# A change to a kernel

A Trainium2 kernel in raw Bass. Each change is traced through the code before it is run; then its result is given, and at the end why.

## The inputs

From the reference program:

~~~python
kernel_name = 'mk_flamingo_gated_d1_seqx_r4_1e13eb'
~~~

The reference program's inputs, by name, type and shape:

~~~text
x: float32 [2, 1024, 256]
ctx_1024: float32 [2, 77, 256]
g_xattn: float32 [1]
g_ffn: float32 [1]
L0_xattn_Wq: float32 [256, 512]
L0_xattn_Wk: float32 [256, 512]
L0_xattn_Wv: float32 [256, 512]
L0_xattn_Wo: float32 [512, 256]
L0_xattn_bo: float32 [256]
L0_ffn_w1: float32 [1024, 256]
L0_ffn_b1: float32 [1024]
L0_ffn_w2: float32 [256, 1024]
L0_ffn_b2: float32 [256]
~~~

## The kernel

This version passes the check below.

~~~python
from contextlib import ExitStack
import concourse.bass as bass
from concourse import mybir
ALU = mybir.AluOpType
ACT = mybir.ActivationFunctionType
AX = mybir.AxisListType
F32 = mybir.dt.float32
BF16 = mybir.dt.bfloat16
F32R = mybir.dt.float32r
I8 = mybir.dt.int8
P = 128
B, N, D = 2, 1024, 256
M = 77
H, HD = 8, 64
INNER = H * HD
F = 1024
DK = D // P
PAIRS = H // 2
HALF = H // 2 * M
HM = H * M
MP = 2 * M
MW = 80
VW = 2 * MW
HMP = H * MW
MC = HMP // P
FC = F // P
TB = N // P
TILES = B * TB
TP = TILES // 2
SCALE = float(HD) ** -0.5
EPS = 1e-5
AQ, WQ = 16.0, 64.0
WARM = (5, 2)
FIRST_OF = (0, 2, 4, 8, 12)
assert M < MW and HMP % P == 0 and VW % 32 == 0
U_PIECES = ((0, 0, 128, 0, 0),
            (1, 0, 32, 0, 128), (1, 32, 32, 1, 0), (1, 64, 64, 1, 32),
            (2, 0, 64, 1, 96), (2, 64, 64, 2, 0),
            (3, 0, 64, 2, 64), (3, 64, 32, 2, 128), (3, 96, 32, 3, 0),
            (4, 0, 128, 3, 32))
PARTS = ((0, 0), (0, 1), (1, 0))
def flamingo_kernel(nc, x, ctx_in, g_xattn, g_ffn, wq, wk, wv, wo, bo, w1, b1, w2, b2, out):
    x_v = x.rearrange("b (p t) d -> p b t d", p=P)
    out_v = out.rearrange("b (p t) d -> p b t d", p=P)
    with ExitStack() as stack:
        def sb(name, shape, dt=F32):
            return stack.enter_context(nc.sbuf_tensor(name, shape, dt))
        def ps(name, shape):
            return stack.enter_context(nc.psum_tensor(name, shape, F32))
        def sem(name):
            return stack.enter_context(nc.semaphore(name))
        x_sb = sb("x_sb", [P, TILES, D])
        ctx_sb = sb("ctx_sb", [M, B, D])
        wq_sb = sb("wq_sb", [P, DK, INNER])
        wk_sb = sb("wk_sb", [P, DK, INNER])
        wv_sb = sb("wv_sb", [P, DK, INNER])
        wo_sb = sb("wo_sb", [P, PAIRS, D])
        w1_sb = sb("w1_sb", [P, FC, D])
        w2_sb = sb("w2_sb", [P, DK, F])
        bo_pad = sb("bo_pad", [P, D])
        g_sb = sb("g_sb", [P, 2])
        b1_sb = sb("b1_sb", [P, FC])
        b2_sb = sb("b2_sb", [P, D])
        ident = sb("ident", [P, P])
        ident_b = sb("ident_b", [P, P], BF16)
        bo_at = sb("bo_at", [P, P])
        warm = sb("warm", [P, 512], BF16)
        mhalf = sb("mhalf", [P, 4])
        ctxT = sb("ctxT", [P, DK, MP])
        wqT = sb("wqT", [P, PAIRS, D])
        kz = sb("kz", [P, B, PAIRS, MP])
        vz = sb("vz", [P, B, PAIRS, VW])
        a_sb = sb("a_sb", [P, 2, B, DK, HM], F32R)
        u_sb = sb("u_sb", [P, 2, B * MC, D], F32R)
        full = sb("full", [P, HM])
        w1q = sb("w1q", [P, FC, D], I8)
        w2q = sb("w2q", [P, DK, F], I8)
        w1T = sb("w1T", [P, DK, F], BF16)
        w2T = sb("w2T", [P, FC, D], BF16)
        b1q = sb("b1q", [P, FC], I8)
        b1z = sb("b1z", [P, FC])
        b2q = sb("b2q", [P, D], I8)
        b2_gated = sb("b2_gated", [P, D])
        tg = sb("tg", [P, 2])
        st1 = sb("st1", [P, TILES, 6])
        mv1 = sb("mv1", [P, TILES, 2])
        ve1 = sb("ve1", [P, TILES])
        nm1 = sb("nm1", [P, TILES])
        rstd1 = sb("rstd1", [P, TILES])
        xn = sb("xn", [P, 2, D])
        xT = sb("xT", [P, 2, 2, DK, P], F32R)
        mx = sb("mx", [P, 2, H])
        probs = sb("probs", [P, 2, HMP])
        den = sb("den", [P, 2, H])
        rden = sb("rden", [P, 2, H])
        pT = sb("pT", [P, 2, 2, HMP], F32R)
        st2 = sb("st2", [P, 2, 6])
        mv2 = sb("mv2", [P, 2, 2])
        ve2 = sb("ve2", [P, 2, 1])
        rstd2 = sb("rstd2", [P, 2, 1])
        nm2 = sb("nm2", [P, 2, 1])
        yq = sb("yq", [P, 2, D], I8)
        x2T = sb("x2T", [P, TP, DK, 2, P], BF16)
        hid_q = sb("hid_q", [P, 4, 512], I8)
        hid = sb("hid", [P, TP, FC, 2, P], BF16)
        sc_ps = ps("sc_ps", [P, 2, 512])
        tr_ps = ps("tr_ps", [P, 1024])
        h_ps = ps("h_ps", [P, 2, 512])
        of_ps = ps("of_ps", [P, 2, 512])
        pT_ps = tr_ps[:, 0:HMP]
        xT_ps = tr_ps[:, HMP:HMP + D]
        attn_ps = of_ps[:, 0, 0:D]
        yT_ps = of_ps[:, 0, D:D + P // 2]
        ffn_ps = of_ps[:, 1, 0:D]
        wT_ps = of_ps[:, 1, :]
        tr_banks = tr_ps[:, :].rearrange("p (a m) -> p a m", a=2)
        sc_v = sc_ps[:, :, 0:HALF].rearrange("p a (h m) -> p a h m", m=M)
        yT_last = {TILES - 2: sc_ps[:, 0, 0:P // 2], TILES - 1: sc_ps[:, 1, 0:P // 2]}
        ffn_last = {TILES - 5: of_ps[:, 0, 0:D], TILES - 4: tr_ps[:, 0:D], TILES - 3: tr_ps[:, 512:512 + D],
                    TILES - 2: sc_ps[:, 0, 0:D], TILES - 1: sc_ps[:, 1, 0:D]}
        def yT_of(T):
            return yT_last[T] if T in yT_last else yT_ps
        def ffn_of(T):
            return ffn_last[T] if T in ffn_last else ffn_ps
        def head_blocks(z, j, q):
            at = q * (z.shape[3] // 2)
            return z[HD * q:HD * q + HD, :, 2 * j:2 * j + 2, at:at + M].rearrange("p b c m -> p c b m")
        def probs_v(T):
            return probs[:, T % 2, :].rearrange("p (h m) -> p h m", m=MW)[:, :, 0:M]
        def pair_bank(j, q):
            return tr_ps[HD * q:HD * q + HD, 512 * j:512 * j + 2 * MP].rearrange("p (c b m) -> p c b m", c=2, b=B)
        a_banks = {(0, 0): sc_ps[:, :, 0:HALF], (0, 1): of_ps[:, :, 0:HALF],
                   (1, 0): h_ps[:, :, 0:HALF], (1, 1): h_ps[:, :, 0:HALF]}
        def a_of(b, c, part):
            return a_sb[:, part, b, c, :].rearrange("p (a m) -> p a m", a=2)
        def u_of(b, n, part):
            return u_sb[:, part, MC * b + 2 * n:MC * b + min(2 * n + 2, MC), :].rearrange("p c n -> p (c n)")
        u_banks = {(0, 0): h_ps[:, 0, :], (0, 1): h_ps[:, 1, :], (0, 2): ffn_ps,
                   (1, 0): h_ps[:, 0, :], (1, 1): h_ps[:, 1, :], (1, 2): ffn_ps}
        x_in = [sem(f"x_in{j}") for j in range(4)]
        ctx_in_sb = sem("ctx_in_sb")
        wk_in, wq_in, wv_in, wo_in, w1_in, w2_in = (sem(n) for n in ("wk_in", "wq_in", "wv_in", "wo_in", "w1_in", "w2_in"))
        g_in, bo_in, b1_in, b2_in = sem("g_in"), sem("bo_in"), sem("b1_in"), sem("b2_in")
        warm_set, zeroed, ident_set, consts, kz_zero, vz_zero, pad_set = (sem(n) for n in (
            "warm_set", "zeroed", "ident_set", "consts", "kz_zero", "vz_zero", "pad_set"))
        ctxT_psum, ctxT_ready = sem("ctxT_psum"), sem("ctxT_ready")
        k_psum, k01_ready, k23_ready = sem("k_psum"), sem("k01_ready"), sem("k23_ready")
        wqT_psum, wqT_ready = sem("wqT_psum"), sem("wqT_ready")
        a_psum, a_high, a_ready = sem("a_psum"), sem("a_high"), sem("a_ready")
        v_psum, v01_ready, v23_ready = sem("v_psum"), sem("v01_ready"), sem("v23_ready")
        u_psum, u_high, u_ready = sem("u_psum"), sem("u_high"), sem("u_ready")
        tg_ready = sem("tg_ready")
        w1_rounded, w2_rounded, wT_psum, w1T_ready, w2T_ready = (sem(n) for n in (
            "w1_rounded", "w2_rounded", "wT_psum", "w1T_ready", "w2T_ready"))
        b1_step, b1_ready, b2_step, b2_ready = sem("b1_step"), sem("b1_ready"), sem("b2_step"), sem("b2_ready")
        st1_done, mv1_ready, ve1_ready, rstd1_ready = (sem(n) for n in (
            "st1_done", "mv1_ready", "ve1_ready", "rstd1_ready"))
        copied, copied_low = sem("copied"), sem("copied_low")
        xn_ready, xT_psum, xT_high, xT_ready = sem("xn_ready"), sem("xT_psum"), sem("xT_high"), sem("xT_ready")
        scores_ready, max_ready, centered, exp_done = sem("scores_ready"), sem("max_ready"), sem("centered"), sem("exp_done")
        den_ready, rden_ready, probs_ready = sem("den_ready"), sem("rden_ready"), sem("probs_ready")
        pT_psum, pT_high, pT_low = sem("pT_psum"), sem("pT_high"), sem("pT_low")
        attn_psum, x1_ready = sem("attn_psum"), sem("x1_ready")
        st2_done, mv2_ready, ve2_ready, rstd2_ready = (sem(n) for n in (
            "st2_done", "mv2_ready", "ve2_ready", "rstd2_ready"))
        yq_ready, yT_psum, x2T_ready = sem("yq_ready"), sem("yT_psum"), sem("x2T_ready")
        hid_psum, hid_rounded, hid_last, hid_ready = sem("hid_psum"), sem("hid_rounded"), sem("hid_last"), sem("hid_ready")
        bias_added = sem("bias_added")
        ffn_psum, result_ready, stored = sem("ffn_psum"), sem("result_ready"), sem("stored")
        block = stack.enter_context(nc.Block())
        def live(T):
            return 0 <= T < TILES
        @block.sync
        def _(sp):
            sp.dma_start(ctx_sb[:, :, :], ctx_in.rearrange("b m d -> m b d")).then_inc(ctx_in_sb, 16)
            sp.dma_start(wk_sb[:, :, :], wk.rearrange("(c p) n -> p c n", p=P)).then_inc(wk_in, 16)
            sp.dma_start(wq_sb[:, :, :], wq.rearrange("(c p) n -> p c n", p=P)).then_inc(wq_in, 16)
            sp.dma_start(x_sb[:, 0:2, :], x_v[:, 0, 0:2, :]).then_inc(x_in[0], 16)
            sp.dma_start(wv_sb[:, :, :], wv.rearrange("(c p) n -> p c n", p=P)).then_inc(wv_in, 16)
            sp.dma_start(x_sb[:, 2:4, :], x_v[:, 0, 2:4, :]).then_inc(x_in[1], 16)
            sp.dma_start(wo_sb[:, :, :], wo.rearrange("(c p) n -> p c n", p=P)).then_inc(wo_in, 16)
            sp.dma_start(g_sb[:, 0:1], g_xattn.rearrange("(a n) -> a n", a=1).to_broadcast([P, 1])).then_inc(g_in, 16)
            sp.dma_start(g_sb[:, 1:2], g_ffn.rearrange("(a n) -> a n", a=1).to_broadcast([P, 1])).then_inc(g_in, 16)
            sp.dma_start(b1_sb[:, :].rearrange("p (q e) -> p q e", e=2),
                         b1.rearrange("(q p e) -> p q e", p=P, e=2)).then_inc(b1_in, 16)
            sp.dma_start(b2_sb[:, :], b2.rearrange("(a n) -> a n", a=1).to_broadcast([P, D])).then_inc(b2_in, 16)
            sp.wait_ge(consts, 3)
            sp.dma_start(bo_pad[0:1, :], bo.rearrange("(a n) -> a n", a=1)).then_inc(bo_in, 16)
            sp.dma_start(x_sb[:, 4:8, :], x_v[:, 0, 4:8, :]).then_inc(x_in[2], 16)
            sp.dma_start(w1_sb[:, :, :].rearrange("p (q e) d -> p q e d", e=2),
                         w1.rearrange("(q p e) d -> p q e d", p=P, e=2)).then_inc(w1_in, 16)
            sp.dma_start(x_sb[:, 8:16, :], x_v[:, 1, :, :]).then_inc(x_in[3], 16)
            sp.dma_start(w2_sb[:, :, :], w2.rearrange("(c p) n -> p c n", p=P)).then_inc(w2_in, 16)
            for p in range(TP - 1):
                b, t = 2 * p // TB, 2 * p % TB
                sp.wait_ge(result_ready, 2 * p + 2)
                sp.dma_start(out_v[:, b, t:t + 2, :], x_sb[:, 2 * p:2 * p + 2, :]).then_inc(stored, 16)
            for T in range(TILES - 2, TILES):
                sp.wait_ge(result_ready, T + 1)
                sp.dma_start(out_v[:, T // TB, T % TB, :], x_sb[:, T, :]).then_inc(stored, 16)
            sp.wait_ge(stored, 16 * (TP + 1))
        @block.gpsimd
        def _(pool):
            nc.gpsimd.memset(ident[:, :], 0.0).then_inc(zeroed, 1)
            nc.gpsimd.memset(bo_at[:, :], 0.0).then_inc(zeroed, 1)
            pool.wait_ge(zeroed, 2)
            nc.gpsimd.affine_select(out=ident[:, :], in_=ident[:, :], compare_op=ALU.not_equal, fill=1.0, base=0,
                                    pattern=[[-1, P]], channel_multiplier=1).then_inc(ident_set, 1)
            pool.wait_ge(ident_set, 1)
            nc.gpsimd.tensor_copy(ident_b[:, :], ident[:, :]).then_inc(consts, 1)
            nc.gpsimd.memset(bo_at[0:1, M:M + 1], 1.0).then_inc(consts, 1)
            nc.gpsimd.memset(bo_pad[:, :], 0.0).then_inc(consts, 1)
            nc.gpsimd.memset(mhalf[:, :], -0.5).then_inc(consts, 1)
            def rstd_first(first, end):
                t = slice(first, end)
                pool.wait_ge(mv1_ready, end)
                if first == 0:
                    pool.wait_ge(consts, 4)
                nc.gpsimd.tensor_scalar(ve1[:, t], mv1[:, t, 1], EPS, 1.0, ALU.add, ALU.mult).then_inc(ve1_ready, 1)
                nc.gpsimd.tensor_scalar(nm1[:, t], mv1[:, t, 0], -1.0, 1.0, ALU.mult, ALU.mult).then_inc(ve1_ready, 1)
                pool.wait_ge(ve1_ready, 2 * len([T for T in FIRST_OF if T <= first]))
                nc.gpsimd.tensor_tensor(rstd1[:, t], ve1[:, t], mhalf[:, 0:end - first], ALU.pow).then_inc(rstd1_ready, end - first)
            def normalise_first(T):
                pool.wait_ge(rstd1_ready, T + 1)
                if T >= 2:
                    pool.wait_ge(xT_psum, T - 1)
                nc.gpsimd.tensor_scalar(xn[:, T % 2, :], x_sb[:, T, :], nm1[:, T:T + 1], rstd1[:, T:T + 1],
                                        ALU.add, ALU.mult).then_inc(xn_ready, 1)
            def softmax_scale(T):
                pool.wait_ge(rden_ready, T + 1)
                nc.gpsimd.tensor_tensor(probs_v(T), probs_v(T), rden[:, T % 2, :].unsqueeze(2).to_broadcast([P, H, M]),
                                        ALU.mult).then_inc(probs_ready, 1)
            def normalise_second(T):
                i = T % 2
                pool.wait_ge(mv2_ready, T + 1)
                nc.gpsimd.tensor_scalar(ve2[:, i, :], mv2[:, i, 1:2], EPS, 1.0 / (AQ * AQ), ALU.add, ALU.mult).then_inc(ve2_ready, 1)
                nc.gpsimd.tensor_scalar(nm2[:, i, :], mv2[:, i, 0:1], -1.0, 1.0, ALU.mult, ALU.mult).then_inc(ve2_ready, 1)
                pool.wait_ge(ve2_ready, 2 * T + 2)
                nc.gpsimd.tensor_tensor(rstd2[:, i, :], ve2[:, i, :], mhalf[:, 0:1], ALU.pow).then_inc(rstd2_ready, 1)
                pool.wait_ge(rstd2_ready, T + 1)
                if T >= 2:
                    pool.wait_ge(yT_psum, T - 1)
                nc.gpsimd.tensor_scalar(yq[:, i, :], x_sb[:, T, :], nm2[:, i, 0:1], rstd2[:, i, 0:1],
                                        ALU.add, ALU.mult).then_inc(yq_ready, 1)
            def a_low(c, n):
                pool.wait_ge(copied, n)
                nc.gpsimd.tensor_tensor(a_sb[:, 1, 1, c, :], full[:, :], a_sb[:, 0, 1, c, :].bitcast(F32),
                                        ALU.subtract).then_inc(copied_low, 1)
            def u_low(n):
                pool.wait_ge(copied, 3)
                nc.gpsimd.tensor_tensor(u_of(1, n, 1), full[:, 0:2 * D], u_of(1, n, 0).bitcast(F32),
                                        ALU.subtract).then_inc(copied_low, 1)
            def hidden_widen(k):
                p, half = k // 2, k % 2
                for n in range(2):
                    if k == FC * 2 - 1 and n == 1:
                        pool.wait_ge(hid_last, 1)
                    else:
                        pool.wait_ge(hid_rounded, 2 * k + n + 1)
                    c = 4 * half + 2 * n
                    nc.gpsimd.tensor_copy(hid[:, p, c:c + 2, :, :].rearrange("p c i r -> p (c i r)"),
                                          hid_q[:, (2 * k + n) % 4, :]).then_inc(hid_ready, 1)
            def hidden_bias():
                pool.wait_ge(b1_in, 16)
                nc.gpsimd.tensor_scalar(b1q[:, :], b1_sb[:, :], WQ, 1.0, ALU.mult, ALU.mult).then_inc(b1_step, 1)
                pool.wait_ge(b1_step, 1)
                nc.gpsimd.tensor_scalar(b1z[:, :], b1q[:, :], AQ / WQ, 1.0, ALU.mult, ALU.mult).then_inc(b1_ready, 1)
            def output_bias():
                pool.wait_ge(b2_in, 16)
                nc.gpsimd.tensor_scalar(b2q[:, :], b2_sb[:, :], WQ, 1.0, ALU.mult, ALU.mult).then_inc(b2_step, 1)
                pool.wait_ge(b2_step, 1)
                pool.wait_ge(tg_ready, 1)
                nc.gpsimd.tensor_scalar(b2_gated[:, :], b2q[:, :], 1.0 / WQ, tg[:, 1:2], ALU.mult, ALU.mult).then_inc(b2_ready, 1)
            def add_bias(T):
                if T == 0:
                    pool.wait_ge(b2_ready, 1)
                pool.wait_ge(yq_ready, T + 1)
                nc.gpsimd.tensor_tensor(x_sb[:, T, :], x_sb[:, T, :], b2_gated[:, :], ALU.add).then_inc(bias_added, 1)
            rstd_first(0, 2)
            normalise_first(0)
            normalise_first(1)
            rstd_first(2, 4)
            normalise_first(2)
            normalise_first(3)
            rstd_first(4, 8)
            softmax_scale(0)
            for s in range(TILES + 4):
                if s == 2:
                    rstd_first(8, 12)
                if live(s + 4):
                    normalise_first(s + 4)
                if live(s - 1):
                    normalise_second(s - 1)
                if live(s + 1):
                    softmax_scale(s + 1)
                if s in (0, 1):
                    a_low(s, s + 1)
                if s == 3:
                    u_low(1)
                if s == 2:
                    hidden_bias()
                    output_bias()
                if 0 <= s - 4:
                    hidden_widen(s - 4)
                if s == 2:
                    add_bias(0)
                if live(s - 1) and s >= 2:
                    add_bias(s - 1)
                if s == 6:
                    rstd_first(12, 16)
        @block.scalar
        def _(act):
            def xT_copy(T):
                act.wait_ge(xT_psum, T + 1)
                nc.scalar.copy(xT[:, T % 2, 0, :, :].rearrange("p c n -> p (c n)"), xT_ps).then_inc(xT_high, 1)
            def exponentials(T):
                act.wait_ge(centered, T + 1)
                nc.scalar.activation(probs_v(T), probs_v(T), ACT.Exp, scale=SCALE).then_inc(exp_done, 1)
            def a_copy(b, c):
                act.wait_ge(a_psum, DK * b + c + 1)
                nc.scalar.copy(a_of(b, c, 0), a_banks[b, c]).then_inc(a_high, 1)
            def u_copy(b, n):
                act.wait_ge(u_psum, 3 * b + n + 1)
                nc.scalar.copy(u_of(b, n, 0), u_banks[b, n]).then_inc(u_high, 1)
            def pT_copy(T):
                act.wait_ge(pT_psum, T + 1)
                nc.scalar.copy(pT[:, T % 2, 0, :], pT_ps).then_inc(pT_high, 1)
            def hidden_round(k, n):
                p, half = k // 2, k % 2
                act.wait_ge(hid_psum, 2 * k + n + 1)
                if 2 * k + n >= 4:
                    act.wait_ge(hid_ready, 2 * k + n - 3)
                for c in range(2):
                    chunk = 4 * half + 2 * n + c
                    ins = nc.scalar.activation(hid_q[:, (2 * k + n) % 4, D * c:D * c + D], h_ps[:, n, D * c:D * c + D],
                                               ACT.Relu, bias=b1z[:, chunk:chunk + 1])
                ins.then_inc(hid_rounded, 1)
            def rowsT_second(T):
                act.wait_ge(yT_psum, T + 1)
                nc.scalar.copy(x2T[:, T // 2, :, T % 2, :],
                               yT_of(T).bitcast(I8).rearrange("p (r c) -> p c r", c=DK)).then_inc(x2T_ready, 1)
            def round_weights(w_in, w_sb, w_q, done):
                act.wait_ge(w_in, 16)
                src, dst = w_sb[:, :, :].rearrange("p a b -> p (a b)"), w_q[:, :, :].rearrange("p a b -> p (a b)")
                for h in range(2):
                    nc.scalar.activation(dst[:, 1024 * h:1024 * h + 1024], src[:, 1024 * h:1024 * h + 1024], ACT.Copy,
                                         scale=WQ).then_inc(done, 1)
            def w1T_copy():
                act.wait_ge(wT_psum, 1)
                src = wT_ps.bitcast(I8).rearrange("p (n c) -> p c n", c=DK)
                for c in range(DK):
                    nc.scalar.activation(w1T[:, c, :], src[:, c, :], ACT.Copy, scale=1 / WQ).then_inc(w1T_ready, 1)
            def w2T_copy():
                act.wait_ge(wT_psum, 2)
                src = wT_ps.bitcast(I8).rearrange("p (q n e) -> p e q n", q=4, e=2)
                dst = w2T[:, :, :].rearrange("p (q e) n -> p e q n", e=2)
                for e in range(2):
                    nc.scalar.activation(dst[:, e, :, :], src[:, e, :, :], ACT.Copy, scale=1 / (WQ * AQ)).then_inc(w2T_ready, 1)
            act.wait_ge(ctxT_psum, 1)
            nc.scalar.copy(ctxT[:, :, :].rearrange("p c n -> p (c n)"), sc_ps[:, 0, 0:DK * MP]).then_inc(ctxT_ready, 1)
            act.wait_ge(kz_zero, 1)
            act.wait_ge(k_psum, 1)
            for q in range(2):
                nc.scalar.copy(head_blocks(kz, 0, q), pair_bank(0, q)).then_inc(k01_ready, 1)
            for j in range(2):
                act.wait_ge(wqT_psum, j + 1)
                nc.scalar.copy(wqT[:, 2 * j:2 * j + 2, :].rearrange("p c n -> p (c n)"), h_ps[:, j, :]).then_inc(wqT_ready, 1)
            a_copy(0, 0)
            a_copy(0, 1)
            act.wait_ge(xT_psum, 2)
            nc.scalar.copy(xT[:, :, 0, :, :].rearrange("p i c n -> p i (c n)"),
                           h_ps[:, 0, :].rearrange("p (i n) -> p i n", i=2)).then_inc(xT_high, 2)
            act.wait_ge(vz_zero, 1)
            act.wait_ge(v_psum, 1)
            for q in range(2):
                nc.scalar.copy(head_blocks(vz, 0, q), pair_bank(0, q)).then_inc(v01_ready, 1)
            act.wait_ge(g_in, 32)
            nc.scalar.activation(tg[:, :], g_sb[:, :], ACT.Tanh).then_inc(tg_ready, 1)
            exponentials(0)
            u_copy(0, 0)
            xT_copy(2)
            u_copy(0, 1)
            u_copy(0, 2)
            for s in range(TILES):
                if s == 0:
                    pT_copy(0)
                    xT_copy(3)
                if live(s + 1):
                    exponentials(s + 1)
                if s > 0:
                    pT_copy(s)
                    if live(s + 3):
                        xT_copy(s + 3)
                if s == 0:
                    a_copy(1, 0)
                    nc.scalar.copy(full[:, :].rearrange("p (a m) -> p a m", a=2), a_banks[1, 0]).then_inc(copied, 1)
                    round_weights(w1_in, w1_sb, w1q, w1_rounded)
                if s == 1:
                    a_copy(1, 1)
                    act.wait_ge(copied_low, 1)
                    nc.scalar.copy(full[:, :].rearrange("p (a m) -> p a m", a=2), a_banks[1, 1]).then_inc(copied, 1)
                    w1T_copy()
                if s == 2:
                    u_copy(1, 0)
                if s == 3:
                    u_copy(1, 1)
                    act.wait_ge(copied_low, 2)
                    nc.scalar.copy(full[:, 0:2 * D], u_banks[1, 1]).then_inc(copied, 1)
                if s == 4:
                    u_copy(1, 2)
                    act.wait_ge(b1_ready, 1)
                if s >= 4:
                    hidden_round(s - 4, 0)
                if s >= 2:
                    rowsT_second(s - 2)
                if s >= 4:
                    hidden_round(s - 4, 1)
                if s == 2:
                    round_weights(w2_in, w2_sb, w2q, w2_rounded)
                if s == 3:
                    w2T_copy()
            for k in range(TILES - 4, TILES):
                if k % 2 == 0:
                    hidden_round(k, 0)
                    if k == TILES - 4:
                        rowsT_second(TILES - 2)
                    hidden_round(k, 1)
                else:
                    hidden_round(k, 0)
                    if k == TILES - 3:
                        hidden_round(k, 1)
                        rowsT_second(TILES - 1)
        @block.vector
        def _(dve):
            nc.vector.memset(warm[:, :], 1.0).then_inc(warm_set, 1)
            nc.vector.memset(kz[:, :, :, :], 0.0).then_inc(kz_zero, 1)
            nc.vector.memset(vz[:, :, :, :], 0.0).then_inc(vz_zero, 1)
            for i in range(2):
                pads = probs[:, i, :].rearrange("p (h m) -> p h m", m=MW)
                nc.vector.memset(pads[:, 1:H, M:MW], 0.0).then_inc(pad_set, 1)
                nc.vector.memset(pads[:, 0, M:M + 1], 1.0).then_inc(pad_set, 1)
                nc.vector.memset(pads[:, 0, M + 1:MW], 0.0).then_inc(pad_set, 1)
            def stats_first(first, end):
                dve.wait_ge(x_in[min(first // 2, 2) if first < TB else 3], 16)
                for T in range(first, end):
                    nc.vector.bn_stats(st1[:, T, :], x_sb[:, T, :]).then_inc(st1_done, 1)
                for T in range(first, end):
                    dve.wait_ge(st1_done, T + 1)
                    nc.vector.bn_aggr(mv1[:, T, :], st1[:, T, :]).then_inc(mv1_ready, 1)
            def center(T):
                i = T % 2
                dve.wait_ge(scores_ready, T + 1)
                nc.vector.tensor_reduce(mx[:, i, :].rearrange("p (a h) -> p a h", a=2), sc_v, AX.X,
                                        ALU.max).then_inc(max_ready, 1)
                dve.wait_ge(max_ready, T + 1)
                if T >= 2:
                    dve.wait_ge(pT_psum, T - 1)
                nc.vector.tensor_tensor(probs_v(T).rearrange("p (a h) m -> p a h m", a=2), sc_v,
                                        mx[:, i, :].rearrange("p (a h) -> p a h", a=2).unsqueeze(3)
                                        .to_broadcast([P, 2, H // 2, M]), ALU.subtract).then_inc(centered, 1)
            def denominators(T):
                i = T % 2
                dve.wait_ge(exp_done, T + 1)
                nc.vector.tensor_reduce(den[:, i, :], probs_v(T), AX.X,
                                        ALU.add).then_inc(den_ready, 1)
                dve.wait_ge(den_ready, T + 1)
                nc.vector.reciprocal(rden[:, i, :], den[:, i, :]).then_inc(rden_ready, 1)
            def a_low(b, c):
                dve.wait_ge(a_high, DK * b + c + 1)
                nc.vector.tensor_tensor(a_of(b, c, 1), a_banks[b, c], a_of(b, c, 0).bitcast(F32), ALU.subtract).then_inc(a_ready, 1)
            def u_low(b, n):
                dve.wait_ge(u_high, 3 * b + n + 1)
                nc.vector.tensor_tensor(u_of(b, n, 1), u_banks[b, n], u_of(b, n, 0).bitcast(F32), ALU.subtract).then_inc(u_ready, 1)
            def rowsT_low(T):
                i = T % 2
                dve.wait_ge(xT_high, T + 1)
                nc.vector.tensor_tensor(xT[:, i, 1, :, :].rearrange("p c n -> p (c n)"), xT_ps,
                                        xT[:, i, 0, :, :].rearrange("p c n -> p (c n)").bitcast(F32),
                                        ALU.subtract).then_inc(xT_ready, 1)
            def probsT_low(T):
                dve.wait_ge(pT_high, T + 1)
                if live(T + 3):
                    dve.wait_ge(xT_high, T + 4)
                nc.vector.tensor_tensor(pT[:, T % 2, 1, :], pT_ps, pT[:, T % 2, 0, :].bitcast(F32),
                                        ALU.subtract).then_inc(pT_low, 1)
            def residual(T):
                dve.wait_ge(attn_psum, T + 1)
                nc.vector.scalar_tensor_tensor(out=x_sb[:, T, :], in0=attn_ps, scalar=tg[:, 0:1], in1=x_sb[:, T, :],
                                               op0=ALU.mult, op1=ALU.add).then_inc(x1_ready, 1)
            def stats_second(T):
                dve.wait_ge(x1_ready, T + 1)
                nc.vector.bn_stats(st2[:, T % 2, :], x_sb[:, T, :]).then_inc(st2_done, 1)
                dve.wait_ge(st2_done, T + 1)
                nc.vector.bn_aggr(mv2[:, T % 2, :], st2[:, T % 2, :]).then_inc(mv2_ready, 1)
            def result(T):
                dve.wait_ge(bias_added, T + 1)
                dve.wait_ge(ffn_psum, T + 1)
                nc.vector.scalar_tensor_tensor(out=x_sb[:, T, :], in0=ffn_of(T), scalar=tg[:, 1:2], in1=x_sb[:, T, :],
                                               op0=ALU.mult, op1=ALU.add).then_inc(result_ready, 1)
            dve.wait_ge(kz_zero, 1)
            dve.wait_ge(k_psum, 2)
            for q in range(2):
                nc.vector.tensor_copy(head_blocks(kz, 1, q), pair_bank(1, q)).then_inc(k23_ready, 1)
            stats_first(0, 2)
            a_low(0, 0)
            stats_first(2, 4)
            a_low(0, 1)
            dve.wait_ge(xT_high, 2)
            nc.vector.tensor_tensor(xT[:, :, 1, :, :].rearrange("p i c n -> p i (c n)"),
                                    h_ps[:, 0, :].rearrange("p (i n) -> p i n", i=2),
                                    xT[:, :, 0, :, :].rearrange("p i c n -> p i (c n)").bitcast(F32),
                                    ALU.subtract).then_inc(xT_ready, 2)
            dve.wait_ge(v_psum, 2)
            dve.wait_ge(vz_zero, 1)
            for q in range(2):
                nc.vector.tensor_copy(head_blocks(vz, 1, q), pair_bank(1, q)).then_inc(v23_ready, 1)
            center(0)
            stats_first(4, 8)
            denominators(0)
            u_low(0, 0)
            rowsT_low(2)
            center(1)
            u_low(0, 1)
            u_low(0, 2)
            dve.wait_ge(tg_ready, 1)
            for s in range(TILES):
                if live(s - 1):
                    residual(s - 1)
                    stats_second(s - 1)
                if s == 0:
                    probsT_low(0)
                if live(s + 1):
                    denominators(s + 1)
                if s > 0:
                    probsT_low(s)
                if live(s + 3):
                    rowsT_low(s + 3)
                if s in (2, 4):
                    u_low(1, s - 2)
                if live(s - 6):
                    result(s - 6)
                if s in (0, 1):
                    stats_first(8 + 2 * s, 10 + 2 * s)
                if s in (3, 5):
                    stats_first(9 + s, 11 + s)
                if live(s + 2):
                    center(s + 2)
            residual(TILES - 1)
            stats_second(TILES - 1)
            for T in range(TILES - 6, TILES - 3):
                result(T)
            dve.wait_ge(hid_psum, 4 * TP)
            dve.wait_ge(hid_ready, 4 * TP - 4)
            for c in range(2):
                chunk = FC - 2 + c
                ins = nc.vector.tensor_scalar(hid_q[:, 3, D * c:D * c + D], h_ps[:, 1, D * c:D * c + D],
                                              b1z[:, chunk:chunk + 1], 0.0, ALU.add, ALU.max)
            ins.then_inc(hid_last, 1)
            for T in range(TILES - 3, TILES):
                result(T)
        @block.tensor
        def _(pe):
            def warm_up(times):
                for _ in range(times):
                    nc.tensor.matmul(of_ps[:, 1, :], warm[:, 0:P], warm[:, :], start=True, stop=True)
            def keysT(w, done, pairs):
                for j in pairs:
                    at = 512 * (j // 2) + MP * (j % 2)
                    for c in range(DK):
                        ins = nc.tensor.matmul(tr_ps[:, at:at + MP], w[:, c, P * j:P * j + P], ctxT[:, c, :],
                                               start=(c == 0), stop=(c == DK - 1))
                ins.then_inc(done, 1)
            def score_weights(b, c):
                for j in range(PAIRS):
                    at = MP * (j % 2)
                    ins = nc.tensor.matmul(a_banks[b, c][:, j // 2, at:at + MP], wqT[:, j, P * c:P * c + P], kz[:, b, j, :],
                                           start=True, stop=True)
                    if (b, c, j) == (0, 0, 1):
                        pe.wait_ge(wqT_ready, 2)
                        pe.wait_ge(k23_ready, 2)
                ins.then_inc(a_psum, 1)
            def output_weights(b, n):
                for c, row, rows, j, col in U_PIECES:
                    if c // 2 != n:
                        continue
                    dst = u_banks[b, n][:, D * (c % 2):D * (c % 2) + D]
                    ins = nc.tensor.matmul(dst[row:row + rows, :], vz[:, b, j, col:col + rows], wo_sb[:, j, :],
                                           start=True, stop=(c > 0), tile_position=(0, row))
                    if c == 0:
                        ins = nc.tensor.matmul(dst, bo_at[:, :], bo_pad[:, :], start=False, stop=True)
                ins.then_inc(u_psum, 1)
            def probsT_read(T):
                pe.wait_ge(pT_low, T + 1)
            def rowsT(T):
                pe.wait_ge(xn_ready, T + 1)
                pe.wait_ge(xT_ready, T)
                if T >= 4:
                    probsT_read(T - 4)
                for c in range(DK):
                    ins = nc.tensor.transpose(xT_ps[:, P * c:P * c + P], xn[:, T % 2, P * c:P * c + P], ident[:, :])
                ins.then_inc(xT_psum, 1)
            def scores(T):
                pe.wait_ge(xT_high, T + 1)
                if T >= 1:
                    pe.wait_ge(centered, T)
                if T == TB:
                    pe.wait_ge(copied_low, DK)
                for p, q in PARTS:
                    if p == 1:
                        pe.wait_ge(xT_ready, T + 1)
                    for c in range(DK):
                        for a in range(2):
                            first, last = (c, p, q) == (0, *PARTS[0]), (c, p, q) == (DK - 1, *PARTS[-1])
                            ins = nc.tensor.matmul(sc_ps[:, a, 0:HALF], xT[:, T % 2, p, c, :],
                                                   a_sb[:, q, T // TB, c, HALF * a:HALF * a + HALF], start=first, stop=last)
                ins.then_inc(scores_ready, 1)
            def probsT(T):
                pe.wait_ge(probs_ready, T + 1)
                if T > 0:
                    probsT_read(T - 1)
                else:
                    pe.wait_ge(pad_set, 6)
                pe.wait_ge(xT_ready, min(T + 3, TILES))
                for c in range(MC):
                    ins = nc.tensor.transpose(pT_ps[:, P * c:P * c + P], probs[:, T % 2, P * c:P * c + P], ident[:, :])
                ins.then_inc(pT_psum, 1)
            def attend(T):
                pe.wait_ge(pT_high, T + 1)
                if T > 0:
                    pe.wait_ge(x1_ready, T)
                if T > 1:
                    pe.wait_ge(x2T_ready, T - 1)
                if T == 0:
                    pe.wait_ge(u_ready, 3)
                if T == TB:
                    pe.wait_ge(u_ready, 5)
                    pe.wait_ge(copied_low, DK + 1)
                for p, q in PARTS:
                    if p == 1:
                        pe.wait_ge(pT_low, T + 1)
                    for c in range(MC):
                        first, last = (c, p, q) == (0, *PARTS[0]), (c, p, q) == (MC - 1, *PARTS[-1])
                        ins = nc.tensor.matmul(attn_ps, pT[:, T % 2, p, P * c:P * c + P], u_sb[:, q, MC * (T // TB) + c, :],
                                               start=first, stop=last)
                ins.then_inc(attn_psum, 1)
            def quantisedT(T):
                pe.wait_ge(yq_ready, T + 1)
                pe.wait_ge(x1_ready, min(T + 2, TILES))
                ins = nc.tensor.transpose(yT_of(T).bitcast(BF16), yq[:, T % 2, :].bitcast(BF16), ident_b[:, :])
                ins.then_inc(yT_psum, 1)
            def hidden(k):
                p, half = k // 2, k % 2
                pe.wait_ge(x2T_ready, 2 * p + 2)
                if k == 0:
                    pe.wait_ge(w1T_ready, 2)
                    pe.wait_ge(u_ready, 4)
                    pe.wait_ge(copied, 3)
                for n in range(2):
                    if k > 0:
                        pe.wait_ge(hid_rounded, 2 * k + n - 1)
                    for c in range(2):
                        chunk = 4 * half + 2 * n + c
                        for d in range(DK):
                            ins = nc.tensor.matmul(h_ps[:, n, D * c:D * c + D], w1T[:, d, P * chunk:P * chunk + P],
                                                   x2T[:, p, d, :, :].rearrange("p i r -> p (i r)"),
                                                   start=(d == 0), stop=(d == DK - 1))
                    ins.then_inc(hid_psum, 1)
            def ffn_half(T, half):
                p, i = T // 2, T % 2
                pe.wait_ge(hid_ready, 4 * p + 2 * half + 2)
                for c in range(4 * half, 4 * half + 4):
                    ins = nc.tensor.matmul(ffn_of(T), hid[:, p, c, i, :], w2T[:, c, :], start=(c == 0), stop=(c == FC - 1))
                if half == 1:
                    ins.then_inc(ffn_psum, 1)
            def ffn_out(T):
                if T == 0:
                    pe.wait_ge(u_ready, 5)
                elif T not in ffn_last:
                    pe.wait_ge(result_ready, T)
                ffn_half(T, 0)
                ffn_half(T, 1)
            def weights1T():
                pe.wait_ge(w1_rounded, 2)
                pe.wait_ge(u_ready, 3)
                pe.wait_ge(consts, 1)
                for n in range(FC):
                    ins = nc.tensor.transpose(wT_ps.bitcast(BF16)[:, P * n:P * n + P], w1q[:, n, :].bitcast(BF16), ident_b[:, :])
                ins.then_inc(wT_psum, 1)
            def weights2T():
                pe.wait_ge(w2_rounded, 2)
                pe.wait_ge(w1T_ready, 2)
                for q in range(4):
                    for o in range(DK):
                        n = DK * q + o
                        ins = nc.tensor.transpose(wT_ps.bitcast(BF16)[:, P * n:P * n + P],
                                                  w2q[:, o, D * q:D * q + D].bitcast(BF16), ident_b[:, :])
                ins.then_inc(wT_psum, 1)
            pe.wait_ge(warm_set, 1)
            warm_up(WARM[0])
            pe.wait_ge(ident_set, 1)
            pe.wait_ge(ctx_in_sb, 16)
            for c in range(DK):
                for b in range(B):
                    ins = nc.tensor.transpose(sc_ps[:, 0, MP * c + M * b:MP * c + M * b + M],
                                              ctx_sb[:, b, P * c:P * c + P], ident[0:M, 0:M])
            ins.then_inc(ctxT_psum, 1)
            warm_up(WARM[1])
            pe.wait_ge(wk_in, 16)
            pe.wait_ge(ctxT_ready, 1)
            keysT(wk_sb, k_psum, (0, 1))
            keysT(wk_sb, k_psum, (2, 3))
            pe.wait_ge(wq_in, 16)
            for j in range(PAIRS):
                for c in range(DK):
                    ins = nc.tensor.transpose(h_ps[:, j // 2, D * (j % 2) + P * c:D * (j % 2) + P * c + P],
                                              wq_sb[:, c, P * j:P * j + P], ident[:, :])
                if j % 2:
                    ins.then_inc(wqT_psum, 1)
            pe.wait_ge(wqT_ready, 1)
            pe.wait_ge(k01_ready, 2)
            score_weights(0, 0)
            score_weights(0, 1)
            pe.wait_ge(wv_in, 16)
            keysT(wv_sb, v_psum, (0, 1))
            for T in range(2):
                pe.wait_ge(xn_ready, T + 1)
                for c in range(DK):
                    ins = nc.tensor.transpose(h_ps[:, 0, D * T + P * c:D * T + P * c + P], xn[:, T, P * c:P * c + P], ident[:, :])
                ins.then_inc(xT_psum, 1)
            keysT(wv_sb, v_psum, (2, 3))
            pe.wait_ge(a_ready, 2)
            scores(0)
            pe.wait_ge(wo_in, 16)
            pe.wait_ge(v01_ready, 2)
            pe.wait_ge(bo_in, 16)
            output_weights(0, 0)
            pe.wait_ge(v23_ready, 2)
            rowsT(2)
            output_weights(0, 1)
            scores(1)
            output_weights(0, 2)
            for s in range(TILES):
                if live(s + 3):
                    rowsT(s + 3)
                probsT(s)
                if s == 0:
                    pe.wait_ge(u_ready, 2)
                    score_weights(1, 0)
                if s == 1:
                    weights1T()
                    pe.wait_ge(copied, 1)
                    score_weights(1, 1)
                if s == 2:
                    pe.wait_ge(copied, 2)
                    output_weights(1, 0)
                if s == 3:
                    output_weights(1, 1)
                    weights2T()
                if s >= 4:
                    hidden(s - 4)
                if s == 4:
                    pe.wait_ge(w2T_ready, 2)
                    output_weights(1, 2)
                if s >= 2:
                    quantisedT(s - 2)
                if s >= 6:
                    ffn_out(s - 6)
                if live(s + 2):
                    scores(s + 2)
                attend(s)
            hidden(TILES - 4)
            quantisedT(TILES - 2)
            ffn_out(TILES - 6)
            hidden(TILES - 3)
            quantisedT(TILES - 1)
            ffn_out(TILES - 5)
            hidden(TILES - 2)
            ffn_out(TILES - 4)
            hidden(TILES - 1)
            ffn_out(TILES - 3)
            pe.wait_ge(x2T_ready, TILES)
            for half in range(2):
                for T in (TILES - 2, TILES - 1):
                    ffn_half(T, half)
_INS = ['x', 'ctx_1024', 'g_xattn', 'g_ffn', 'L0_xattn_Wq', 'L0_xattn_Wk', 'L0_xattn_Wv', 'L0_xattn_Wo', 'L0_xattn_bo',
        'L0_ffn_w1', 'L0_ffn_b1', 'L0_ffn_w2', 'L0_ffn_b2']
_OUTS = [((2, 1024, 256), 'float32')]
def kernel(**inputs):
    import numpy as _np
    import concourse.bacc as _bacc
    from concourse import mybir as _mybir
    from concourse.bass_utils import run_bass_kernel_spmd as _run
    nc = _bacc.Bacc("TRN2", target_bir_lowering=False, num_devices=1)
    arrays, args = {}, []
    for name in _INS:
        a = _np.ascontiguousarray(inputs[name])
        arrays[f"in_{name}_dram"] = a
        args.append(nc.dram_tensor(f"in_{name}_dram", a.shape, _mybir.dt.from_np(a.dtype), kind="ExternalInput").ap())
    for i, (shape, dtype) in enumerate(_OUTS):
        dt = _mybir.dt.from_np(_np.dtype(dtype))
        args.append(nc.dram_tensor(f"out_{i}_dram", shape, dt, kind="ExternalOutput").ap())
    flamingo_kernel(nc, *args)
    r = _run(nc, [arrays], core_ids=[0])
    got = tuple(r.results[0][f"out_{i}_dram"] for i in range(len(_OUTS)))
    return got[0]
~~~

## The check

Each version is built for the chip and then run in the instruction-level simulator with its race detector on. The run must end, and the outputs must be finite and agree with the reference within bounds. A version can fail by a data race, a semaphore race, a deadlock, NaN or inf, wrong values, a read of memory that it has not written, or a refusal by the build. The simulator fills memory that was never written with NaN and refuses most reads of bytes that still belong to an earlier tile. The race detector takes semaphore waits and drains, with what follows from them, as order. Queue order serves between TensorE's matmuls and transposes, except in the row-tile case below; on another engine it does not order a compute instruction's write after an earlier compute instruction's read, whatever the distance. It also counts as data races, when nothing orders them, two engines on one PSUM bank and 32-partition quadrant, reads included; two matmuls from different row tiles of one tiling mode into one bank and quadrant; and two Pool instructions in which different Q7 cores both read or both write the same 16 partitions, the cores being counted from each operand's start partition. A wait on an engine's compute instruction covers its earlier compute instructions. Most reads of SBUF or PSUM bytes last written under another tensor's name are refused, padding included.

## Change 1, to the kernel above

~~~diff
--- before.py
+++ after.py
@@ -32,6 +32,7 @@
 AQ, WQ = 16.0, 64.0
 WARM = (5, 2)
 FIRST_OF = (0, 2, 4, 8, 12)
+K_LAST = TILES - 4
 assert M < MW and HMP % P == 0 and VW % 32 == 0
 U_PIECES = ((0, 0, 128, 0, 0),
             (1, 0, 32, 0, 128), (1, 32, 32, 1, 0), (1, 64, 64, 1, 32),
@@ -164,7 +165,8 @@
         st2_done, mv2_ready, ve2_ready, rstd2_ready = (sem(n) for n in (
             "st2_done", "mv2_ready", "ve2_ready", "rstd2_ready"))
         yq_ready, yT_psum, x2T_ready = sem("yq_ready"), sem("yT_psum"), sem("x2T_ready")
-        hid_psum, hid_rounded, hid_last, hid_ready = sem("hid_psum"), sem("hid_rounded"), sem("hid_last"), sem("hid_ready")
+        hid_psum, hid_rounded, hid_ready = sem("hid_psum"), sem("hid_rounded"), sem("hid_ready")
+        hid_rounded_dve, hid_ready_dve = sem("hid_rounded_dve"), sem("hid_ready_dve")
         bias_added = sem("bias_added")
         ffn_psum, result_ready, stored = sem("ffn_psum"), sem("result_ready"), sem("stored")
         block = stack.enter_context(nc.Block())
@@ -250,16 +252,12 @@
                 pool.wait_ge(copied, 3)
                 nc.gpsimd.tensor_tensor(u_of(1, n, 1), full[:, 0:2 * D], u_of(1, n, 0).bitcast(F32),
                                         ALU.subtract).then_inc(copied_low, 1)
-            def hidden_widen(k):
+            def hidden_widen(k, n):
                 p, half = k // 2, k % 2
-                for n in range(2):
-                    if k == FC * 2 - 1 and n == 1:
-                        pool.wait_ge(hid_last, 1)
-                    else:
-                        pool.wait_ge(hid_rounded, 2 * k + n + 1)
-                    c = 4 * half + 2 * n
-                    nc.gpsimd.tensor_copy(hid[:, p, c:c + 2, :, :].rearrange("p c i r -> p (c i r)"),
-                                          hid_q[:, (2 * k + n) % 4, :]).then_inc(hid_ready, 1)
+                pool.wait_ge(hid_rounded, 2 * k + 1 + n if k <= K_LAST else 2 * K_LAST + 2 + k - K_LAST)
+                c = 4 * half + 2 * n
+                nc.gpsimd.tensor_copy(hid[:, p, c:c + 2, :, :].rearrange("p c i r -> p (c i r)"),
+                                      hid_q[:, (2 * k + n) % 4, :]).then_inc(hid_ready, 1)
             def hidden_bias():
                 pool.wait_ge(b1_in, 16)
                 nc.gpsimd.tensor_scalar(b1q[:, :], b1_sb[:, :], WQ, 1.0, ALU.mult, ALU.mult).then_inc(b1_step, 1)
@@ -284,7 +282,7 @@
             normalise_first(3)
             rstd_first(4, 8)
             softmax_scale(0)
-            for s in range(TILES + 4):
+            for s in range(TILES):
                 if s == 2:
                     rstd_first(8, 12)
                 if live(s + 4):
@@ -300,14 +298,20 @@
                 if s == 2:
                     hidden_bias()
                     output_bias()
-                if 0 <= s - 4:
-                    hidden_widen(s - 4)
+                if s >= 4:
+                    hidden_widen(s - 4, 0)
+                    hidden_widen(s - 4, 1)
                 if s == 2:
                     add_bias(0)
                 if live(s - 1) and s >= 2:
                     add_bias(s - 1)
                 if s == 6:
                     rstd_first(12, 16)
+            normalise_second(TILES - 1)
+            hidden_widen(K_LAST + 1, 0)
+            add_bias(TILES - 1)
+            hidden_widen(K_LAST + 2, 0)
+            hidden_widen(K_LAST + 3, 0)
         @block.scalar
         def _(act):
             def xT_copy(T):
@@ -328,7 +332,11 @@
             def hidden_round(k, n):
                 p, half = k // 2, k % 2
                 act.wait_ge(hid_psum, 2 * k + n + 1)
-                if 2 * k + n >= 4:
+                if k == K_LAST + 2:
+                    act.wait_ge(hid_ready_dve, 1)
+                elif k == K_LAST + 3:
+                    act.wait_ge(hid_ready, 2 * K_LAST + 1)
+                elif k >= 2:
                     act.wait_ge(hid_ready, 2 * k + n - 3)
                 for c in range(2):
                     chunk = 4 * half + 2 * n + c
@@ -419,17 +427,13 @@
                     round_weights(w2_in, w2_sb, w2q, w2_rounded)
                 if s == 3:
                     w2T_copy()
-            for k in range(TILES - 4, TILES):
-                if k % 2 == 0:
-                    hidden_round(k, 0)
-                    if k == TILES - 4:
-                        rowsT_second(TILES - 2)
-                    hidden_round(k, 1)
-                else:
-                    hidden_round(k, 0)
-                    if k == TILES - 3:
-                        hidden_round(k, 1)
-                        rowsT_second(TILES - 1)
+            hidden_round(K_LAST, 0)
+            hidden_round(K_LAST, 1)
+            rowsT_second(TILES - 2)
+            hidden_round(K_LAST + 1, 0)
+            rowsT_second(TILES - 1)
+            hidden_round(K_LAST + 2, 0)
+            hidden_round(K_LAST + 3, 0)
         @block.vector
         def _(dve):
             nc.vector.memset(warm[:, :], 1.0).then_inc(warm_set, 1)
@@ -497,6 +501,25 @@
                 dve.wait_ge(ffn_psum, T + 1)
                 nc.vector.scalar_tensor_tensor(out=x_sb[:, T, :], in0=ffn_of(T), scalar=tg[:, 1:2], in1=x_sb[:, T, :],
                                                op0=ALU.mult, op1=ALU.add).then_inc(result_ready, 1)
+            def hidden_round(k):
+                dve.wait_ge(hid_psum, 2 * k + 2)
+                if k == K_LAST + 1:
+                    dve.wait_ge(hid_ready, 2 * K_LAST)
+                else:
+                    dve.wait_ge(hid_ready_dve, k - K_LAST)
+                for c in range(2):
+                    chunk = 4 * (k % 2) + 2 + c
+                    ins = nc.vector.tensor_scalar(hid_q[:, (2 * k + 1) % 4, D * c:D * c + D], h_ps[:, 1, D * c:D * c + D],
+                                                  b1z[:, chunk:chunk + 1], 0.0, ALU.add, ALU.max)
+                ins.then_inc(hid_rounded_dve, 1)
+            def hidden_widen(k, n):
+                if k == K_LAST:
+                    dve.wait_ge(hid_rounded, 2 * k + n + 1)
+                else:
+                    dve.wait_ge(hid_rounded_dve, k - K_LAST)
+                c = 4 * (k % 2) + 2 * n
+                nc.vector.tensor_copy(hid[:, k // 2, c:c + 2, :, :].rearrange("p c i r -> p (c i r)"),
+                                      hid_q[:, (2 * k + n) % 4, :]).then_inc(hid_ready_dve, 1)
             dve.wait_ge(kz_zero, 1)
             dve.wait_ge(k_psum, 2)
             for q in range(2):
@@ -547,15 +570,17 @@
                     center(s + 2)
             residual(TILES - 1)
             stats_second(TILES - 1)
-            for T in range(TILES - 6, TILES - 3):
-                result(T)
-            dve.wait_ge(hid_psum, 4 * TP)
-            dve.wait_ge(hid_ready, 4 * TP - 4)
-            for c in range(2):
-                chunk = FC - 2 + c
-                ins = nc.vector.tensor_scalar(hid_q[:, 3, D * c:D * c + D], h_ps[:, 1, D * c:D * c + D],
-                                              b1z[:, chunk:chunk + 1], 0.0, ALU.add, ALU.max)
-            ins.then_inc(hid_last, 1)
+            hidden_widen(K_LAST, 0)
+            result(TILES - 6)
+            hidden_widen(K_LAST, 1)
+            hidden_round(K_LAST + 1)
+            hidden_widen(K_LAST + 1, 1)
+            result(TILES - 5)
+            hidden_round(K_LAST + 2)
+            hidden_widen(K_LAST + 2, 1)
+            result(TILES - 4)
+            hidden_round(K_LAST + 3)
+            hidden_widen(K_LAST + 3, 1)
             for T in range(TILES - 3, TILES):
                 result(T)
         @block.tensor
@@ -656,7 +681,9 @@
                     pe.wait_ge(u_ready, 4)
                     pe.wait_ge(copied, 3)
                 for n in range(2):
-                    if k > 0:
+                    if k > K_LAST + 1:
+                        pe.wait_ge(*((hid_rounded, K_LAST + k) if n == 0 else (hid_rounded_dve, k - K_LAST - 1)))
+                    elif k > 0:
                         pe.wait_ge(hid_rounded, 2 * k + n - 1)
                     for c in range(2):
                         chunk = 4 * half + 2 * n + c
@@ -667,7 +694,13 @@
                     ins.then_inc(hid_psum, 1)
             def ffn_half(T, half):
                 p, i = T // 2, T % 2
-                pe.wait_ge(hid_ready, 4 * p + 2 * half + 2)
+                k = 2 * p + half
+                if k < K_LAST:
+                    pe.wait_ge(hid_ready, 2 * k + 2)
+                else:
+                    pe.wait_ge(hid_ready_dve, k - K_LAST + 2)
+                if k > K_LAST:
+                    pe.wait_ge(hid_ready, K_LAST + k - 1)
                 for c in range(4 * half, 4 * half + 4):
                     ins = nc.tensor.matmul(ffn_of(T), hid[:, p, c, i, :], w2T[:, c, :], start=(c == 0), stop=(c == FC - 1))
                 if half == 1:
@@ -768,15 +801,17 @@
                 if live(s + 2):
                     scores(s + 2)
                 attend(s)
-            hidden(TILES - 4)
+            hidden(K_LAST)
             quantisedT(TILES - 2)
             ffn_out(TILES - 6)
-            hidden(TILES - 3)
+            pe.wait_ge(x1_ready, TILES)
+            ffn_half(TILES - 5, 0)
+            hidden(K_LAST + 1)
             quantisedT(TILES - 1)
-            ffn_out(TILES - 5)
-            hidden(TILES - 2)
+            ffn_half(TILES - 5, 1)
+            hidden(K_LAST + 2)
             ffn_out(TILES - 4)
-            hidden(TILES - 1)
+            hidden(K_LAST + 3)
             ffn_out(TILES - 3)
             pe.wait_ge(x2T_ready, TILES)
             for half in range(2):
~~~

### Trace

1. Hunks in order.
 - `K_LAST = TILES - 4` = 12.
 - `hid_last` goes; `hid_rounded_dve` and `hid_ready_dve` arrive.
 - Pool `hidden_widen(k, n)` gets a new wait. Its loop ends at s = 15, followed by a tail with widenings (13,0), (14,0), (15,0) around `add_bias(15)`.
 - ACT `hidden_round` has new slot waits and a new tail without n = 1 for k = 13..15.
 - DVE gains `hidden_round(k)` for 13, 14, 15 (n = 1) and `hidden_widen` for (12,0), (12,1), (13,1), (14,1), (15,1), mixed with the results.
 - PE `hidden` gets new waits before it rewrites `h_ps` for k > 13.
 - PE `ffn_half` gets new waits before it reads `hid`.
 - The PE tail splits `ffn_out(11)` around `hidden(13)` and adds `x1_ready >= 16`.

2. Semaphore ledger.
 - `hid_rounded` (ACT only): k = 0..11 give 24, (12,0) 25, (12,1) 26, (13,0) 27, (14,0) 28, (15,0) 29.
 - `hid_ready` (Pool only): s = 4..15 give k = 0..11, so 24; (13,0) 25, (14,0) 26, (15,0) 27.
 - `hid_rounded_dve`: (13,1) 1, (14,1) 2, (15,1) 3.
 - `hid_ready_dve`: (12,0) 1, (12,1) 2, (13,1) 3, (14,1) 4, (15,1) 5.
 - Each has one incrementing engine, so no wait can be met by a rival increment.

3. Do the widenings wait for their own rounding? Pool k = 13 waits `2*12+2+1` = 27, then 28 and 29, all exact. For k = 0 the wait is 1 and 2; for k = 11 it is 23 and 24. DVE (12,0) and (12,1) wait 25 and 26; (13..15,1) wait `hid_rounded_dve` 1, 2, 3. All match.

4. Is a `hid_q` slot, (2k+n) % 4, rewritten too early?
 - ACT (12,0), slot 0, waits `hid_ready` 21, the widening of (10,0). ACT (13,0), slot 2, waits 23, that of (11,0).
 - ACT (14,0), slot 0, waits `hid_ready_dve` 1, the widening of (12,0). ACT (15,0), slot 2, waits `hid_ready` 25, that of (13,0).
 - DVE k = 13, slot 3, waits 24, for (11,1). DVE k = 14, slot 1, waits `hid_ready_dve` 2. DVE k = 15, slot 3, waits 3.
 Every previous reader is covered, and through it the previous writer.

5. Are the new operands legal? DVE `tensor_scalar` reads `h_ps` bank 1 in PSUM and writes int8 SBUF, the form that the removed tail used. DVE `tensor_copy` goes from int8 SBUF to BF16 SBUF. `b1z` was written by Pool before `b1_ready`. DVE itself does not wait on `b1_ready`, but ACT waited on it before its first `hidden_round`, and DVE's wait on `hid_rounded` 25 carries that order. No refusal shows.

6. PE `hidden(k)` over `h_ps` bank 0.
 - k = 12 waits 23 and 24; k = 13 waits 25 and 26. Exact.
 - k = 14, n = 0 waits `K_LAST + k` = 26, while ACT's read for (13,0) is increment 27. Does anything else cover it? `pe.wait_ge(x2T_ready, 2 * p + 2)` with p = 7 asks for 16, which `rowsT_second(15)` gives. ACT issues that after `hidden_round(K_LAST + 1, 0)`, and a wait on an engine's compute instruction covers its earlier compute instructions. The k = 14 case closes.

7. k = 15, n = 0 waits `12 + 15` = 27, while ACT's read of bank 0 for (14,0) is increment 28. `x2T_ready` 16 comes before that read on ACT, so it gives no help. PE work in between is `hidden(14)` n = 1 and `ffn_out(12)`, whose waits are examined next: `hid_rounded_dve` 1, `hid_ready_dve` 2 and 3, and `hid_ready` 24. DVE work up to `hid_ready_dve` 3 waits on `hid_rounded` 26 at most. Nothing follows ACT's (14,0). PE may write `h_ps[:, 0, ...]` for k = 15 while ACT reads k = 14. The Trainium skill's PSUM page says that a TensorE write beside a ScalarE read in one bank and quadrant is a collision that the hardware does not arbitrate. Here nothing orders the two accesses.

8. For n = 1: k = 14 waits `hid_rounded_dve` 1, k = 15 waits 2. These are exact for DVE's reads of bank 1.

9. PE `ffn_half` against the writers of `hid`.
 - T = 10 and 11: k = 10 waits 22 and k = 11 waits 24, right.
 - T = 12, half 0: k = 12 waits `hid_ready_dve` 2, right.
 - T = 12, half 1: k = 13 waits `hid_ready_dve` 3 and `hid_ready >= 12+13-1` = 24. Chunks 4 and 5 of `hid[:, 6]` are written by Pool's (13,0), increment 25.
 Does another route cover that Pool copy? `yq_ready` 16 comes from `normalise_second(15)`, before the copy. DVE's (13,1) widening sits behind a wait on `hid_ready` 24. ACT's only wait on 25 is in round (15,0), which needs `hid_psum` 31 from a later PE instruction. No route exists, so the matmul read and the Pool write are unordered.
 - The same holds for k = 15: the wait is 26 and the writer gives 27.

10. What would a run see at that read? ACT's (13,0) rounding is done by `x2T_ready` 16, and PE then runs `hidden(14)`'s eight matmuls and half 0 of T = 12 before the read. Pool's copy may well land in time, so stale or NaN data is not assured. The missing order is there on any schedule.

11. Could a deadlock come first? `hidden(12)` needs `x2T_ready` 14, given at s = 15. DVE's (12,0) needs 25. `ffn_out(10)` needs `result_ready` 10, and T = 0..9 are done. `hidden(13)` needs 14 and rounds 25, 26. DVE k = 13 needs `hid_psum` 28 and `hid_ready` 24. `result(11)` follows `ffn_half(11, 1)`, which waits only on 24. `hidden(14)` and `ffn_out(12)` need DVE 1 and 3, both issued before `result(11)`. `result(12)` comes after `hidden_widen(14, 1)`, whose `hid_psum` 30 comes from `hidden(14)`. No cycle.

12. The early `ffn_half(11, 0)` writes `of_ps` bank 0: `residual(15)` is covered by the new `x1_ready` 16, and ACT's read of yT 13 by `x2T_ready` 14. `hidden(13)` and yT 15 use other banks, so the accumulation group keeps its bits.

13. Weighing. The kernel builds and should terminate. Two thresholds are one too low without cover: `K_LAST + k - 1` leaves the matmul reads of `hid` for k = 13, 14, 15 unordered against Pool's writes, and `K_LAST + k` at k = 15 leaves PE's write of `h_ps` bank 0 unordered against ACT's read. The detector judges order rather than timing, so a data race is the forecast, the k = 13 `hid` read being met first.

Verdict before the run: it fails with a data race (chance of passing: 4 in 100).

### Result

The version failed with a data race.

~~~text
RaceCondition: Single-core race (core 0)
READ(hid) without proper synchronization with prior op WRITE(hid) which is Pool instruction #170, but this READ is only synchronized with Pool instructions through #169.
Prior Instruction I-426 :  PL TensorCopy wait:S[hid_rounded]>=27 out=[dt.bfloat16@hid_set+13312:[[16384, 128], [1, 512]]] in=[dt.int8@hid_q_set+1024:[[2048, 128], [1, 512]]]  update:S[hid_ready]++1
Current Instruction I-2414 :  PE Matmult wait:S[hid_ready]>=24 out=[dt.float32@tr_ps_set:[[1024, 128], [1, 256]]] in=[dt.bfloat16@w2T_set+1024:[[2048, 128], [1, 256]], dt.bfloat16@hid_set+13312:[[16384, 128], [1, 128]]] start_tensor_calc=False stop_tensor_calc=False tile_size=(128, 128) tile_position=(0, 0) 
~~~

## Trying a fix

Step 9 found this: Pool #170 is widening (13,0), waiting `hid_rounded` 27 and writing `hid` offset 13312, chunk 4 of `hid[:, 6]`. PE's Matmult waits `hid_ready` 24; the writer gives 25. Repair needs exact counts 25..27, plus the `h_ps` count 28 for step 7's k = 15.

~~~diff
--- before.py
+++ after.py
@@ -683,5 +683,5 @@
                 for n in range(2):
                     if k > K_LAST + 1:
-                        pe.wait_ge(*((hid_rounded, K_LAST + k) if n == 0 else (hid_rounded_dve, k - K_LAST - 1)))
+                        pe.wait_ge(*((hid_rounded, K_LAST + k + 1) if n == 0 else (hid_rounded_dve, k - K_LAST - 1)))
                     elif k > 0:
                         pe.wait_ge(hid_rounded, 2 * k + n - 1)
@@ -701,5 +701,5 @@
                     pe.wait_ge(hid_ready_dve, k - K_LAST + 2)
                 if k > K_LAST:
-                    pe.wait_ge(hid_ready, K_LAST + k - 1)
+                    pe.wait_ge(hid_ready, K_LAST + k)
                 for c in range(4 * half, 4 * half + 4):
                     ins = nc.tensor.matmul(ffn_of(T), hid[:, p, c, i, :], w2T[:, c, :], start=(c == 0), stop=(c == FC - 1))
~~~

For k = 13, 14, 15 the `hid` reads now wait `hid_ready` 25, 26, 27, and bank 0 of `h_ps` is rewritten only after `hid_rounded` 27 and 28. The new risk is a deadlock, but ACT (13,0) and (14,0) need only `hid_psum` 27 and 29, `hid_ready` 23 and `hid_ready_dve` 1, and Pool (13,0) needs nothing later from PE. The slot waits recount as exact, so a hidden second fault is unlikely. Chance of passing: 93 in 100.

The patched version passed the check.

The run confirms that the check passes with both waits raised; no run tested either hunk alone, and the patched version was not run on a chip. The patch cures the fault and adds no surplus order: the count 27 at k = 14 was already implied by `x2T_ready` 16. It gives up no part of the change. The forecast's "need only" is too narrow: by ACT's order, (13,0) and (14,0) also stand behind `yT_psum` 15 and 16.

## Why change 1 failed

The deciding rule is in the message: a wait orders PE only after the Pool instructions that its count reaches. PE's order ends at #169, the `yq` write, had through `yq_ready`. Before the change Pool widened everything, so `4 * p + 2 * half + 2` was exact. The architecture page says that engines run in parallel and unsynchronised access is a real hazard, so a chip is exposed too; how often was not run.

The trace in hindsight. Step 9 decided it: the message names that very pair, after the other routes from Pool's copy had been checked and found absent. The result settles step 10's doubt for the check: order is judged, so whether the copy would land in time did not matter. The second fault, step 7's, was not reported by the run; its arithmetic holds on recount, and the patched version asks for 12 + 15 + 1 = 28 there. Step 6's cover for k = 14 through `x2T_ready` 16 also holds.

To carry over. When part of a counted stream moves to another engine with its own semaphore, tabulate each semaphore's increments afresh and compare the threshold of every wait on them, at each index that the move touches, with the increment of the write or read that it must follow. A lower threshold is safe only where another route gives the same order, as `x2T_ready` 16 did at k = 14.
